# Gated wave-mixing scan with layer norms and top-two-of-eight expert routing

A Trainium2 kernel in raw Bass, and a series of changes to it. Each change is traced through the code, then its result is given.

Eight sequences of 512 rows are handled in two groups of four. For each group the tensor, scalar and vector engines run a nine-step scan that alternates phase matmuls in `F`, sine waves, mixing matmuls in `Z` and transposes in `T`, and then normalise and gate the rows. `route` turns each row's two picked experts into row positions, and `pool` sends the rows by indirect DMA into `sorted_x`, which holds 80 tiles of 128 rows. The tensor engine then runs each tile through its expert's gate, up and down matmuls, `pool` scatters the results to `y_tok`, and the vector engine adds the two results per row and normalises again. Counting semaphores order the engine blocks against each other, with DMA completions counted by 16.

## The inputs

The reference program's inputs, by name, type and shape:

~~~text
L0_attn_x: float32 [8, 512, 128]
L0_attn_attn_W: float32 [128, 256]
L0_attn_attn_b: float32 [256]
L0_attn_freq_W: float32 [256, 64]
L0_attn_freq_b: float32 [64]
L0_attn_out_W: float32 [128, 128]
L0_attn_out_b: float32 [128]
L0_attn_proj_W: float32 [128, 128]
L0_attn_proj_b: float32 [128]
L0_attn_identity: float32 [128]
L0_ffn_gate_w: float32 [8, 128]
L0_ffn_gate_up_proj: float32 [8, 1024, 128]
L0_ffn_down_proj: float32 [8, 128, 512]
~~~

## The kernel

This version passes the check below. Parts that the changes do not touch are left out, as marked.

~~~python
from contextlib import ExitStack
import concourse.bass as bass
from concourse import mybir
ALU = mybir.AluOpType
ACT = mybir.ActivationFunctionType
AX = mybir.AxisListType
F32 = mybir.dt.float32
F16 = mybir.dt.float16
BF16 = mybir.dt.bfloat16
I32 = mybir.dt.int32
U32 = mybir.dt.uint32
P = 128
NSEQ, LEN, C = 8, 512, 128
STEPS = 9
PAD = LEN // 2
CH = LEN // P
NT = NSEQ * CH
GROUPS = 2
SG, NTG = NSEQ // GROUPS, NT // GROUPS
E, HID = 8, 512
HC = HID // P
TOPK = 2
TG = NTG * TOPK + E
TILES = GROUPS * TG
ROW = C + 2
ITEMS = STEPS * SG
QUADS = TILES // 4
X_SCALE = 2.0 ** 10
W_TOP = 2.0 ** 14
EPS_MAX, EPS_LN = 1e-6, 1e-5
MAGIC = 1.5 * 2.0 ** 23
INV_TWO_PI = 0.15915494309189535
TWO_PI = 6.2831850
NEG = -3.0e38
def build(nc, x_rows, x_cols, attn_W, attn_bq, attn_bv, freq_W, freq_b, out_W, out_b, proj_W, proj_b,
          ident_col, gate_T, gu_T, dn_T, out):
    ctx = ExitStack()
    with ctx:
        def sb(name, shape, dt=F32):
            return ctx.enter_context(nc.sbuf_tensor(name, shape, dt))
        def ps(name, shape, dt=F32):
            return ctx.enter_context(nc.psum_tensor(name, shape, dt))
        def sem(name):
            return ctx.enter_context(nc.semaphore(name))
# ... lines 45 to 98 left out
        weight_raw = sb("weight_raw", [P, TOPK, NTG])
        wsum = sb("wsum", [P, NTG])
        tile_count = sb("tile_count", [P, NTG, E])
        ones_f = sb("ones_f", [P, NT])
        count_to = sb("count_to", [P, NTG, E])
        place = sb("place", [P, NTG, E])
        e_tiles = sb("e_tiles", [P, E])
        e_tiles_r = sb("e_tiles_r", [P, E])
        e_end = sb("e_end", [P, E])
        e_base = sb("e_base", [P, E])
        pos_f = sb("pos_f", [P, TOPK, NT])
        pos = sb("pos", [P, TOPK, NT], U32)
        tile_no = sb("tile_no", [1, TG, E])
        tile_ge = sb("tile_ge", [1, TG, E])
        tile_expert_f = sb("tile_expert_f", [1, TG])
        tile_expert = sb("tile_expert", [1, TILES], I32)
        send = sb("send", [P, NTG, TOPK, ROW])
        target = sb("target", [P, NT, TOPK], U32)
        row_tile = sb("row_tile", [P, 2, ROW])
        meta = sb("meta", [P, 4, 2])
        col_tile = sb("col_tile", [P, 2, 2, P], F16)
        act_gate = turns_rounded
        hidden = turns
        y_tile = sb("y_tile", [P, 4, C])
        y_back = waves[:, :, :].rearrange("p n (t k c) -> p n t k c", t=2, k=TOPK)
        y_sum = z_scaled[:, :, 0:2, :]
        stats2 = sb("stats2", [P, NT, 6])
        mean_var2 = sb("mean_var2", [P, NT, 2])
        std2 = sb("std2", [P, NT])
        rstd2 = sb("rstd2", [P, NT])
        eps_ln = sb("eps_ln", [P, 1])
        bank = [ps(f"bank{i}", [P, LEN]) for i in range(8)]
        F, Z, T = bank[0:2], bank[2:4], bank[4:6]
        sorted_x = nc.dram_tensor("sorted_x", [TILES * P, ROW], F32, kind="Internal").ap()
        y_tok = nc.dram_tensor("y_tok", [NT * P * TOPK + TILES * P, C], F32, kind="Internal").ap()
# ... lines 134 to 204 left out
        SMALL = 12
        @block.sync
        def _(sp):
            for dst, src in ((w_attn[:, :], attn_W), (b_q[:, :], attn_bq), (b_v[:, :], attn_bv),
                             (w_freq_raw[:, :, :], freq_W), (w_out[:, :], out_W), (w_proj[:, :], proj_W),
                             (w_gate[:, :], gate_T), (bias_row[:, 0, :], freq_b), (bias_row[:, 1, :], out_b),
                             (bias_row[:, 2, :], proj_b), (idc[:, :], ident_col)):
                sp.dma_start(dst, src).then_inc(loaded_small, 16)
            sp.dma_start(xT[:, :, :], x_cols.rearrange("c (t p) -> c t p", p=P)).then_inc(loaded_xT, 16)
            sp.dma_start(x1[:, :, :], x_rows).then_inc(loaded_rows, 16)
            sp.dma_start(w_raw[:, :, :], gu_T).then_inc(loaded_experts, 16)
            sp.dma_start(w_dn[:, :, :, :], dn_T).then_inc(loaded_experts, 16)
            def load_rows(i, k):
                if not isinstance(i, int) or i >= 2:
                    sp.wait_ge(row_turned, i - 1)
                    sp.wait_ge(meta_ready, i - 1)
                sp.dma_start(row_tile[:, k, :], sorted_x[bass.ds(i * P, P), :]).then_inc(row_loaded[k], 16)
            def load_y(pair, k, half):
                if half:
                    sp.wait_ge(y_summed, pair - 1)
                sp.dma_start(y_back[:, k, :, :, :],
                             y_tok[bass.ds(pair * 2 * P * TOPK, 2 * P * TOPK), :].rearrange(
                                 "(t p k) c -> p t k c", p=P, k=TOPK)).then_inc(y_fetched[k], 16)
            sp.wait_ge(sent, 16 * TOPK * NTG)
            for i in range(4):
                load_rows(i, i % 2)
            with sp.Fori(1, TG // 4) as quad:
                for r in range(4):
                    load_rows(quad * 4 + r, r % 2)
            sp.wait_ge(sent, 16 * TOPK * NT)
            with sp.Fori(TG // 4, TG // 4 + 2) as quad:
                for r in range(4):
                    load_rows(quad * 4 + r, r % 2)
            for r in range(4):
                sp.wait_ge(y_stored[r], 16 * (TG // 4))
            load_y(0, 0, False)
            load_y(1, 1, False)
            for r in range(4):
                load_rows((TG // 4 + 2) * 4 + r, r % 2)
            for r in range(4):
                load_rows((TG // 4 + 3) * 4 + r, r % 2)
            with sp.Fori(1, NTG // 4) as n:
                for k in range(2):
                    load_y(n * 2 + k, k, True)
                    for r in range(4):
                        load_rows((n * 2 + (k + TG // 4 + 2)) * 4 + r, r % 2)
            for r in range(4):
                sp.wait_ge(y_stored[r], 16 * QUADS)
            for pair in range(NTG // 2, NT // 2):
                load_y(pair, pair % 2, True)
            for b in range(NSEQ):
                sp.wait_ge(out_ready, (b + 1) * CH)
                sp.dma_start(out[b * LEN:(b + 1) * LEN, :].rearrange("(t p) c -> p t c", p=P),
                             x1[:, b * CH:(b + 1) * CH, :]).then_inc(out_stored, 16)
            sp.wait_ge(out_stored, 16 * NSEQ)
        @block.gpsimd
        def _(pool):
            nc.gpsimd.iota(iota_p[:, :], pattern=[[1, P]], base=0, channel_multiplier=-1,
                           allow_small_or_imprecise_dtypes=True).then_inc(iota_done, 1)
            nc.gpsimd.iota(tile_no[:, :, :], pattern=[[1, TG], [0, E]], base=0, channel_multiplier=0,
                           allow_small_or_imprecise_dtypes=True).then_inc(iota_done, 1)
            nc.gpsimd.iota(rank_key[:, :, :], pattern=[[0, NTG], [-1, E]], base=E, channel_multiplier=0,
                           allow_small_or_imprecise_dtypes=True).then_inc(iota_done, 1)
            nc.gpsimd.iota(target[:, :, :], pattern=[[P * TOPK, NT], [1, TOPK]], base=0,
                           channel_multiplier=TOPK).then_inc(target_ready, 1)
            pool.wait_ge(blank_ready, 1)
            slots = send[:, :, :, :].rearrange("p t k c -> p (t k) c")
            at, n = 0, 0
            while at < TILES:
                wide = min(NTG * TOPK, TILES - at)
                if n:
                    pool.wait_ge(filled, 16 * n)
                nc.gpsimd.iota(slots[:, 0:wide, C + 1:C + 2].bitcast(U32), pattern=[[P, wide], [0, 1]],
                               base=NT * P * TOPK + at * P, channel_multiplier=1).then_inc(send_step, 1)
                pool.wait_ge(send_step, n + 1)
                pool.dma_start(sorted_x[at * P:(at + wide) * P, :].rearrange("(t p) c -> p t c", p=P),
                               slots[:, 0:wide, :]).then_inc(filled, 16)
                at += wide
                n += 1
            pool.wait_ge(filled, 16 * n)
            pool.wait_ge(max_ready, 1)
            nc.gpsimd.partition_all_reduce(w_max_all[:, :], w_max[:, :], P, bass.bass_isa.ReduceOp.max)\
                .then_inc(max_all, 1)
            def send_rows(j, k):
                nc.gpsimd.indirect_dma_start(
                    out=sorted_x, out_offset=bass.IndirectOffsetOnAxis(ap=pos[:, k, j:j + 1], axis=0),
                    in_=send[:, j % NTG, k, :], in_offset=None).then_inc(sent, 16)
            def store_y(r):
                nc.gpsimd.indirect_dma_start(
                    out=y_tok, out_offset=bass.IndirectOffsetOnAxis(ap=meta[:, r, 1:2].bitcast(U32), axis=0),
                    in_=y_tile[:, r, :], in_offset=None).then_inc(y_stored[r], 16)
            pool.wait_ge(rows_ready, 1)
            for j in range(NTG):
                for k in range(TOPK):
                    send_rows(j, k)
            for e in range(E):
                pool.wait_ge(high_ready, 2 * (e + 1))
                nc.gpsimd.tensor_tensor(w_low[:, e, :], w_raw[:, e, :], w_high[:, e, :], ALU.subtract)\
                    .then_inc(low_ready, 1)
            pool.wait_ge(rows_ready, 2)
            later = [(j, k) for j in range(NTG, NT) for k in range(TOPK)]
            for n in range(4):
                send_rows(*later[n])
            at = 4
            for i in range(TG):
                for j, k in later[at:at + 1]:
                    send_rows(j, k)
                at += 1
                pool.wait_ge(y_ready, i + 1)
                store_y(i % 4)
            with pool.Fori(TG // 4, QUADS) as quad:
                for r in range(4):
                    pool.wait_ge(y_ready, quad * 4 + (r + 1))
                    pool.sem_inc(y_taken, 1)
                    store_y(r)
        @block.tensor
        def _(pe):
            pe.wait_ge(loaded_small, 16 * 11)
            pe.wait_ge(loaded_xT, 16)
            for b in range(NSEQ):
                if b >= 2:
                    pe.wait_ge(q_ready, b - 1)
                nc.tensor.matmul(F[b % 2][:, :], w_attn[:, 0:C], xT[:, b * CH:(b + 1) * CH, :],
                                 start=True, stop=True).then_inc(q0_done, 1)
            pe.wait_ge(q_ready, NSEQ)
            pe.wait_ge(consts_ready, 1)
            def angles(b, shift):
                k = b % 2
                nc.tensor.matmul(F[k][:, :], bias_split[:, 0, :], ones_bf[:, :], start=True, stop=False)
                nc.tensor.matmul(F[k][:, :], w_freq[:, 0, :], q[:, b, bass.ds(PAD - shift, LEN)], start=False, stop=False)
                nc.tensor.matmul(F[k][:, :], w_freq[:, 1, :], q[:, b, PAD:PAD + LEN],
                                 start=False, stop=True).then_inc(f_done, 1)
            def mix(b):
                k = b % 2
                nc.tensor.matmul(Z[k][:, :], ones_bf[:, 0:P], bias_split[:, 1:2, :].broadcast_to([P, CH, P]),
                                 start=True, stop=False, skip_group_check=True)
                for c in range(CH):
                    last = nc.tensor.matmul(Z[k][:, c * P:(c + 1) * P], waves[:, k, c * P:(c + 1) * P], w_out[:, :],
                                            start=False, stop=(c == CH - 1), skip_group_check=True)
                last.then_inc(z_done, 1)
            def turn(b):
                k = b % 2
                for c in range(CH):
                    last = nc.tensor.transpose(T[k][:, c * P:(c + 1) * P], z_scaled[:, k, c, :], identity[:, :])
                last.then_inc(turned, 1)
            def scan(g):
                first = g * ITEMS
                b0 = g * SG
                for b in range(SG):
                    m = first + b
                    if m >= 2:
                        pe.wait_ge(turns_ready, m - 1)
                    angles(b0 + b, 1)
                    if b >= 1:
                        pe.wait_ge(waves_ready, m)
                        if m >= 3:
                            pe.wait_ge(scaled, m - 2)
                        mix(b0 + b - 1)
                    if b >= 2:
                        pe.wait_ge(scaled, m - 1)
                        if m >= 4:
                            pe.wait_ge(q_ready, NSEQ + m - 3)
                        turn(b0 + b - 2)
                with pe.Fori(1, STEPS) as s:
                    for b in range(SG):
                        m = s * SG + (first + b)
                        pe.wait_ge(q_ready, m + (NSEQ - SG + 1))
                        pe.wait_ge(turns_ready, m - 1)
                        angles(b0 + b, 1 << s)
                        pe.wait_ge(waves_ready, m)
                        pe.wait_ge(scaled, m - 2)
                        mix(b0 + (b - 1) % SG)
                        pe.wait_ge(scaled, m - 1)
                        pe.wait_ge(q_ready, m + (NSEQ - 3))
                        turn(b0 + (b - 2) % SG)
                end = first + ITEMS
                pe.wait_ge(waves_ready, end)
                pe.wait_ge(scaled, end - 2)
                mix(b0 + SG - 1)
                for m in (end - 2, end - 1):
                    pe.wait_ge(scaled, m + 1)
                    pe.wait_ge(q_ready, NSEQ + m - 1)
                    turn(b0 + SG - (end - m))
            def values(b):
                if b % SG >= 2:
                    pe.wait_ge(gated_ready, b - 1)
                else:
                    pe.wait_ge(scaled, (b // SG + 1) * ITEMS)
                nc.tensor.matmul(Z[b % 2][:, :], w_attn[:, C:2 * C], xT[:, b * CH:(b + 1) * CH, :],
                                 start=True, stop=True).then_inc(v_done, 1)
            def project(b):
                k = b % 2
# ... lines 397 to 399 left out
                else:
                    pe.wait_ge(res_ready, b - 1)
                nc.tensor.matmul(F[k][:, :], ones_bf[:, 0:P], bias_split[:, 2:3, :].broadcast_to([P, CH, P]),
                                 start=True, stop=False, skip_group_check=True)
                for c in range(CH):
                    last = nc.tensor.matmul(F[k][:, c * P:(c + 1) * P], gated[:, k, c * P:(c + 1) * P], w_proj[:, :],
                                            start=False, stop=(c == CH - 1), skip_group_check=True)
                last.then_inc(proj_done, 1)
            def gate(b):
                pe.wait_ge(x1T_ready, b + 1)
                for c in range(CH):
                    j = b % SG * CH + c
                    last = nc.tensor.matmul(bank[6][:, j * E:(j + 1) * E], x1T[:, b % 2, c * P:(c + 1) * P], w_gate[:, :],
                                            start=True, stop=True, skip_group_check=True)
                last.then_inc(gate_read, 1)
            def norm_and_route(g):
                bs = range(g * SG, (g + 1) * SG)
# ... lines 417 to 419 left out
                    project(b)
                    if b + 2 in bs:
                        values(b + 2)
                pe.wait_ge(q_ready, NSEQ + (g + 1) * ITEMS)
                for b in bs:
                    pe.wait_ge(x1_ready, (b + 1) * CH)
                    if b >= 2:
                        pe.wait_ge(x1T_ready, b - 1)
                    for c in range(CH):
                        last = nc.tensor.transpose(T[b % 2][:, c * P:(c + 1) * P], x1[:, b * CH + c, :], identity[:, :])
                    last.then_inc(x1T_done, 1)
                    if b > bs[0]:
                        gate(b - 1)
                gate(bs[-1])
                pe.wait_ge(picked_ready, g + 1)
                nc.tensor.matmul(bank[7][:, 0:NTG * E], before[:, :], picked[:, :, :], start=True, stop=True,
                                 skip_group_check=True)\
                    .then_inc(counts_done, 1)
                nc.tensor.matmul(bank[7][:, NTG * E:2 * NTG * E], ones_bf[:, 0:P], picked[:, :, :], start=True,
                                 stop=True, skip_group_check=True)\
                    .then_inc(counts_done, 1)
            for g in range(GROUPS):
                scan(g)
                norm_and_route(g)
            pe.wait_ge(routed, GROUPS)
            pe.wait_ge(loaded_experts, 32)
            pe.wait_ge(high_ready, 2 * E)
            pe.wait_ge(low_ready, E)
            def turn_rows(i, k):
                pe.wait_ge(row_loaded[k], (i // 2 + 1) * 16 if isinstance(i, int) else (i - k) * 8 + 16)
                if not isinstance(i, int) or i >= 2:
                    pe.wait_ge(col_ready, i - 1)
                halves = row_tile[:, k, 0:C].bitcast(F16)
                to = bank[(4, 7)[k]][:, 0:P].bitcast(F16)
                nc.tensor.transpose(to[:, 0:P], halves[:, 0:P], identity_h[:, :])
                nc.tensor.transpose(to[:, P:2 * P], halves[:, P:2 * P], identity_h[:, :]).then_inc(row_turned, 1)
            def gate_up(k, e, half):
                for c in range(HC):
                    at = half * HID + c * P
                    to = bank[2 * half + k][:, c * P:(c + 1) * P]
                    high = w_high[:, bass.ds(e, 1), at:at + P].rearrange("p a n -> p (a n)")
                    low = w_low[:, bass.ds(e, 1), at:at + P].rearrange("p a n -> p (a n)")
                    nc.tensor.matmul(to, high, col_tile[:, k, 1, :], start=True, stop=False, skip_group_check=True)
                    nc.tensor.matmul(to, high, col_tile[:, k, 0, :], start=False, stop=False, skip_group_check=True)
                    last = nc.tensor.matmul(to, low, col_tile[:, k, 0, :], start=False, stop=True,
                                            skip_group_check=True)
                last.then_inc((gate_done, up_done)[half], 1)
            def down(i, k):
                e = expert_of(i)
                pe.wait_ge(hidden_ready, i + 1)
                if not isinstance(i, int) or i >= 2:
                    pe.wait_ge(y_ready, i - 1)
                for c in range(HC):
                    last = nc.tensor.matmul(bank[5 + k][:, 0:C], hidden[:, k, c * P:(c + 1) * P],
                                            w_dn[:, bass.ds(e, 1), c, :].rearrange("p a n -> p (a n)"),
                                            start=(c == 0), stop=(c == HC - 1))
                last.then_inc(y_done, 1)
            def expert_of(i):
                return pe.value_load(tile_expert[0:1, bass.ds(i, 1)], min_val=0, max_val=E - 1)
            def slot(i, k):
                if not isinstance(i, int) or i + 1 < TILES:
                    turn_rows(i + 1, 1 - k)
                e = expert_of(i)
                pe.wait_ge(col_ready, i + 1)
                if not isinstance(i, int) or i >= 2:
                    pe.wait_ge(act_ready, i - 1)
                gate_up(k, e, 0)
                if not isinstance(i, int) or i >= 2:
                    pe.wait_ge(hidden_ready, i - 1)
                gate_up(k, e, 1)
                if not isinstance(i, int) or i >= 1:
                    down(i - 1, 1 - k)
            pe.wait_ge(x1T_ready, NSEQ)
            turn_rows(0, 0)
            for i in range(4):
                slot(i, i % 2)
            with pe.Fori(1, QUADS - 1) as quad:
                for r in range(4):
                    slot(quad * 4 + r, r % 2)
            for i in range(TILES - 4, TILES):
                slot(i, i % 2)
            down(TILES - 1, 1)
        @block.scalar
        def _(act):
            act.wait_ge(loaded_small, 16 * 11)
            for b in range(NSEQ):
                act.wait_ge(q0_done, b + 1)
                nc.scalar.activation(q[:, b, PAD:PAD + LEN], F[b % 2][:, :], ACT.Identity,
                                     bias=b_q[:, 0:1]).then_inc(q_ready, 1)
            def round_turns(k):
                nc.scalar.activation(turns_rounded[:, k, :], F[k][:, :], ACT.Copy, bias=MAGIC).then_inc(rounded, 1)
            def wave(k):
                nc.scalar.activation(waves[:, k, :], turns[:, k, :], ACT.Sin, scale=-TWO_PI).then_inc(waves_ready, 1)
            def take_q(b):
                nc.scalar.activation(q[:, b, PAD:PAD + LEN], T[b % 2][:, :], ACT.Copy).then_inc(q_ready, 1)
            def scan(g):
                first = g * ITEMS
                b0 = g * SG
                for b in range(SG):
                    m = first + b
                    act.wait_ge(f_done, m + 1)
                    if m >= 2:
                        act.wait_ge(turns_ready, m - 1)
                    round_turns(b % 2)
                    if b >= 2:
                        act.wait_ge(turned, m - 1)
                        take_q(b0 + b - 2)
                    act.wait_ge(turns_ready, m + 1)
                    if m >= 2:
                        act.wait_ge(z_done, m - 1)
                    wave(b % 2)
                if g == 1:
                    act.wait_ge(scale_ready, 1)
                with act.Fori(1, STEPS) as s:
                    for b in range(SG):
                        m = s * SG + (first + b)
                        act.wait_ge(f_done, m + 1)
                        act.wait_ge(turns_ready, m - 1)
                        round_turns(b % 2)
                        act.wait_ge(turned, m - 1)
                        take_q(b0 + (b - 2) % SG)
                        act.wait_ge(turns_ready, m + 1)
                        act.wait_ge(z_done, m - 1)
                        if g == 1 and b == 3:
                            act.wait_ge(high_ready, s * 2 - 1)
                        wave(b % 2)
                        if g == 1 and b == 1:
                            raw = w_raw[:, bass.ds(s - 1, 1), :].rearrange("p a n -> p (a n)")
                            high = w_high[:, bass.ds(s - 1, 1), :].rearrange("p a n -> p (a n)")
                            nc.scalar.activation(high, raw, ACT.Copy, scale=w_scale[:, 0:1]).then_inc(high_ready, 1)
                        if g == 1 and b == 3:
                            raw = w_raw[:, bass.ds(s - 1, 1), :].rearrange("p a n -> p (a n)")
                            nc.scalar.activation(raw, raw, ACT.Copy, scale=w_scale[:, 0:1]).then_inc(high_ready, 1)
                for m in (first + ITEMS - 2, first + ITEMS - 1):
                    act.wait_ge(turned, m + 1)
                    take_q(b0 + SG - (first + ITEMS - m))
            def norm_and_route(g):
                t0, t1 = g * NTG, (g + 1) * NTG
                act.wait_ge(norm_step, t1 + g)
                nc.scalar.activation(std[:, t0:t1], mean_var[:, t0:t1, 1], ACT.Sqrt, bias=eps_ln[:, 0:1])\
# ... lines 560 to 566 left out
                nc.scalar.activation(probs[:, :, :], shifted[:, :, :], ACT.Exp).then_inc(exp_done, 1)
                act.wait_ge(filled if g == 0 else sent, 16 * 3 if g == 0 else 16 * TOPK * NTG)
                act.wait_ge(x1_ready, t1)
                for k in range(TOPK):
# ... lines 571 to 578 left out
            def silu(k):
                nc.scalar.activation(act_gate[:, k, :], bank[k][:, :], ACT.Silu, scale=unscale[:, 0:1])\
                    .then_inc(act_ready, 1)
            def take_y(i, r, again):
                act.wait_ge(y_done, i + 1)
                act.wait_ge(meta_ready, i + 1)
                if not isinstance(again, int) or again >= 1:
                    act.wait_ge(y_stored[r], again * 16)
                nc.scalar.activation(y_tile[:, r, :], bank[5 + r % 2][:, 0:C], ACT.Copy,
                                     scale=meta[:, r, 0:1]).then_inc(y_ready, 1)
            def slot(quad, r):
                i = quad * 4 + r
                act.wait_ge(gate_done, i + 1)
                if not isinstance(i, int) or i >= 2:
                    act.wait_ge(hidden_ready, i - 1)
                silu(r % 2)
                if not isinstance(i, int) or i >= 1:
                    take_y(i - 1, (r - 1) % 4, quad if r else quad - 1)
# ... lines 597 to 605 left out
            take_y(TILES - 1, 3, QUADS - 1)
            act.wait_ge(var_ready, NT)
            nc.scalar.activation(std2[:, :], mean_var2[:, :, 1], ACT.Sqrt, bias=eps_ln[:, 0:1]).then_inc(std2_ready, 1)
        @block.vector
        def _(dve):
            made = [0]
            def const(ins):
                made[0] += 1
                ins.then_inc(const_step, 1)
            def settle():
                dve.wait_ge(const_step, made[0])
            V = nc.vector
# ... lines 618 to 632 left out
            settle()
            for n in range(3):
                src = bias_f[:, :] if n == 0 else bias_row[:, n, :]
                const(V.tensor_copy(bias_split[0:1, n, :], src))
                settle()
                const(V.tensor_tensor(left[:, 0, :], src, bias_split[0:1, n, :], ALU.subtract))
                settle()
                const(V.tensor_copy(bias_split[32:33, n, :], left[:, 0, :]))
                settle()
                const(V.tensor_copy(left[:, 1, :], bias_split[32:33, n, :]))
                settle()
                const(V.tensor_tensor(left[:, 1, :], left[:, 0, :], left[:, 1, :], ALU.subtract))
                settle()
                const(V.tensor_copy(bias_split[64:65, n, :], left[:, 1, :]))
            settle()
            V.memset(w_max_e[:, :], 0.0).then_inc(consts_ready, 1)
            def take_turns(k):
                V.scalar_tensor_tensor(out=turns[:, k, :], in0=turns_rounded[:, k, :], scalar=-MAGIC,
                                       in1=F[k][:, :], op0=ALU.add, op1=ALU.subtract).then_inc(turns_ready, 1)
            def scale(m, k):
                z = Z[k][:, :].rearrange("p (t c) -> p t c", c=C)
                V.tensor_reduce(z_max[:, k, :], z, AX.X, ALU.max, apply_absolute_value=True).then_inc(scale_step, 1)
                dve.wait_ge(scale_step, m * 3 + 1)
                V.tensor_scalar(z_max_eps[:, k, :], z_max[:, k, :], EPS_MAX, None, ALU.add).then_inc(scale_step, 1)
                dve.wait_ge(scale_step, m * 3 + 2)
                V.reciprocal(z_inv[:, k, :], z_max_eps[:, k, :]).then_inc(scale_step, 1)
                dve.wait_ge(scale_step, m * 3 + 3)
                V.tensor_tensor(z_scaled[:, k, :, :], z, z_inv[:, k, :].unsqueeze(2).broadcast_to([P, CH, C]),
                                ALU.mult).then_inc(scaled, 1)
            def scan(g):
                first = g * ITEMS
                for b in range(SG):
                    m = first + b
                    dve.wait_ge(rounded, m + 1)
                    if m >= 2:
                        dve.wait_ge(waves_ready, m - 1)
                    take_turns(b % 2)
                    if b >= 1:
                        dve.wait_ge(z_done, m)
                        if m >= 3:
                            dve.wait_ge(turned, m - 2)
                        scale(m - 1, (b - 1) % 2)
                if g == 0:
                    dve.wait_ge(loaded_experts, 32)
                with dve.Fori(1, STEPS) as s:
                    for b in range(SG):
                        m = s * SG + (first + b)
                        dve.wait_ge(rounded, m + 1)
                        dve.wait_ge(waves_ready, m - 1)
                        take_turns(b % 2)
                        dve.wait_ge(z_done, m)
                        dve.wait_ge(turned, m - 2)
                        scale(m - 1, (b - 1) % 2)
                        if g == 0 and b == 0:
                            V.tensor_reduce(w_max_e[:, bass.ds(s - 1, 1)],
                                            w_raw[:, bass.ds(s - 1, 1), :].rearrange("p a n -> p (a n)"), AX.X,
                                            ALU.max, apply_absolute_value=True).then_inc(w_step, 1)
                end = first + ITEMS
                dve.wait_ge(z_done, end)
                dve.wait_ge(turned, end - 2)
                scale(end - 1, (SG - 1) % 2)
            def weight_scale():
                dve.wait_ge(w_step, E)
                V.tensor_reduce(w_max[:, :], w_max_e[:, :], AX.X, ALU.max).then_inc(max_ready, 1)
            def weight_scale_end():
                dve.wait_ge(max_all, 1)
                V.tensor_scalar(w_power[:, :].bitcast(I32), w_max_all[:, :].bitcast(I32), 0x7F800000, None,
                                ALU.bitwise_and).then_inc(w_step, 1)
                dve.wait_ge(w_step, E + 1)
                V.tensor_scalar(w_power[:, :], w_power[:, :], 2.0 ** -100, None, ALU.max).then_inc(w_step, 1)
                dve.wait_ge(w_step, E + 2)
                V.reciprocal(w_inv[:, :], w_power[:, :]).then_inc(w_step, 1)
                V.tensor_scalar(unscale[:, :], w_power[:, :], 1.0 / (W_TOP * X_SCALE), None, ALU.mult)\
                    .then_inc(w_step, 1)
                dve.wait_ge(w_step, E + 4)
                V.tensor_scalar(w_scale[:, :], w_inv[:, :], W_TOP, None, ALU.mult).then_inc(scale_ready, 1)
            step = [0]
            def link(ins):
                step[0] += 1
                ins.then_inc(route_step, 1)
                dve.wait_ge(route_step, step[0])
            def over_e(x):
                return x.unsqueeze(2).broadcast_to([P, NTG, E])
            def gate_q(b):
                dve.wait_ge(q_ready, NSEQ + (b // SG + 1) * ITEMS - SG + b % SG + 1)
                dve.wait_ge(v_done, b + 1)
                if b >= 2:
                    dve.wait_ge(proj_done, b - 1)
                V.scalar_tensor_tensor(out=gated[:, b % 2, :], in0=Z[b % 2][:, :], scalar=b_v[:, 0:1],
                                       in1=q[:, b, PAD:PAD + LEN], op0=ALU.add, op1=ALU.mult).then_inc(gated_ready, 1)
            def norm1(g):
                bs = range(g * SG, (g + 1) * SG)
# ... lines 725 to 727 left out
                for b in bs:
# ... lines 729 to 731 left out
                    rows = x1[:, b * CH:(b + 1) * CH, :].rearrange("p t c -> p (t c)")
                    V.tensor_tensor(rows, F[b % 2][:, :], rows, ALU.add).then_inc(res_ready, 1)
                    dve.wait_ge(res_ready, b + 1)
                    for j in range(b * CH, (b + 1) * CH):
                        V.bn_stats(stats[:, j, :], x1[:, j, :]).then_inc(stats_step, 1)
# ... lines 737 to 742 left out
                for j in range(t0, t1):
                    V.tensor_scalar(x1[:, j, :], x1[:, j, :], mean_var[:, j, 0:1], rstd[:, j:j + 1],
                                    ALU.subtract, ALU.mult).then_inc(x1_ready, 1)
            def choose(k, values):
                link(V.tensor_tensor(work[:, :, :], values, over_e(col[:, :]), ALU.is_equal))
                link(V.tensor_tensor(work[:, :, :], work[:, :, :], rank_key[:, :, :], ALU.mult))
                link(V.tensor_reduce(col[:, :], work[:, :, :], AX.X, ALU.max))
                link(V.tensor_tensor(pick[k][:, :, :], rank_key[:, :, :], over_e(col[:, :]), ALU.is_equal))
            def route(g):
# ... lines 752 to 763 left out
                choose(1, masked[:, :, :])
                V.tensor_tensor(picked[:, :, :], pick[0][:, :, :], pick[1][:, :, :], ALU.add).then_inc(picked_ready, 1)
                dve.wait_ge(high_sent, TOPK * g + 1)
                V.scalar_tensor_tensor(out=send[:, :, 0, C // 2:C].bitcast(F16), in0=x1[:, t0:t1, :], scalar=X_SCALE,
                                       in1=send[:, :, 0, 0:C // 2].bitcast(F16), op0=ALU.mult, op1=ALU.subtract)\
# ... lines 769 to 795 left out
                link(V.tensor_tensor(place[:, :, :], bank[7][:, 0:NTG * E].rearrange("p (t e) -> p t e", e=E),
                                     place[:, :, :], ALU.add))
                link(V.tensor_scalar(e_base[:, :], e_base[:, :], float(P), float(g * TG * P), ALU.mult, ALU.add))
                link(V.tensor_tensor(place[:, :, :], place[:, :, :],
                                     e_base[:, :].unsqueeze(1).broadcast_to([P, NTG, E]), ALU.add))
                for k in range(TOPK):
                    link(V.tensor_tensor(work[:, :, :], place[:, :, :], pick[k][:, :, :], ALU.mult))
                    link(V.tensor_reduce(pos_f[:, k, t0:t1], work[:, :, :], AX.X, ALU.add))
                dve.wait_ge(rows_step, g + 1)
                dve.wait_ge(moved, 2 * (g + 1))
                dve.wait_ge(high_sent, TOPK * (g + 1))
                V.tensor_copy(pos[:, :, t0:t1], pos_f[:, :, t0:t1]).then_inc(rows_ready, 1)
                link(V.tensor_tensor(tile_ge[:, :, :], tile_no[:, :, :],
                                     e_end[0:1, :].unsqueeze(1).broadcast_to([1, TG, E]), ALU.is_ge))
                link(V.tensor_reduce(tile_expert_f[:, :], tile_ge[:, :, :], AX.X, ALU.add))
                V.tensor_scalar(tile_expert[:, g * TG:(g + 1) * TG], tile_expert_f[:, :], float(E - 1), None,
                                ALU.min).then_inc(routed, 1)
                dve.wait_ge(routed, g + 1)
            for g in range(GROUPS):
                scan(g)
                if g == 0:
                    weight_scale()
                norm1(g)
                if g == 0:
                    weight_scale_end()
                route(g)
            def take_cols(i, k, r, again):
                dve.wait_ge(row_turned, i + 1)
                if not isinstance(i, int) or i >= 2:
                    dve.wait_ge(up_done, i - 1)
                V.tensor_copy(col_tile[:, k, :, :].rearrange("p a n -> p (a n)"),
                              bank[(4, 7)[k]][:, 0:P].bitcast(F16)).then_inc(col_ready, 1)
                if not isinstance(again, int) or again >= 1:
                    dve.wait_ge(y_stored[r], again * 16)
                V.tensor_copy(meta[:, r, :].bitcast(U32), row_tile[:, k, C:ROW].bitcast(U32)).then_inc(meta_ready, 1)
            def slot(quad, r, last=False):
                i = quad * 4 + r
                k = r % 2
                if not last:
                    take_cols(i + 1, 1 - k, (r + 1) % 4, quad if r < 3 else quad + 1)
                dve.wait_ge(act_ready, i + 1)
                dve.wait_ge(up_done, i + 1)
                if not isinstance(i, int) or i >= 2:
                    dve.wait_ge(y_done, i - 1)
                V.scalar_tensor_tensor(out=hidden[:, k, :], in0=bank[2 + k][:, :], scalar=unscale[:, 0:1],
                                       in1=act_gate[:, k, :], op0=ALU.mult, op1=ALU.mult).then_inc(hidden_ready, 1)
            def add_up(pair, k, fetched):
                dve.wait_ge(y_fetched[k], fetched * 16)
                V.tensor_tensor(y_sum[:, k, :, :], y_back[:, k, :, 0, :], y_back[:, k, :, 1, :], ALU.add)\
                    .then_inc(y_summed, 1)
                dve.wait_ge(y_summed, pair + 1)
                V.tensor_tensor(x1[:, bass.ds(pair * 2, 2), :], x1[:, bass.ds(pair * 2, 2), :], y_sum[:, k, :, :],
                                ALU.add).then_inc(merged, 1)
                dve.wait_ge(merged, pair + 1)
                for n in range(2):
                    V.bn_stats(stats2[:, bass.ds(pair * 2 + n, 1), :].rearrange("p a n -> p (a n)"),
                               x1[:, bass.ds(pair * 2 + n, 1), :].rearrange("p a n -> p (a n)"))\
                        .then_inc(stats2_ready, 1)
# ... lines 854 to 880 left out
            for j in range(NT):
                V.tensor_scalar(x1[:, j, :], x1[:, j, :], mean_var2[:, j, 0:1], rstd2[:, j:j + 1],
                                ALU.subtract, ALU.mult).then_inc(out_ready, 1)
def kernel(**inputs):
    import numpy as np
# ... lines 886 to 910 left out
    for name, v in host.items():
        v = np.ascontiguousarray(v)
        arrays[name] = v
        args.append(nc.dram_tensor(name, v.shape, mybir.dt.from_np(v.dtype), kind="ExternalInput").ap())
    out = nc.dram_tensor("out_rows", (NT * P, C), F32, kind="ExternalOutput").ap()
# ... lines 916 to 919 left out
~~~

## The check

Each version is built for the chip and then run in the instruction-level simulator with its race detector on. The run must end, and the outputs must be finite and agree with the reference within bounds. A version can fail by a data race (a PSUM bank conflict among them), a semaphore race, a deadlock, NaN or inf, wrong values, a read of memory that it has not written, or a refusal by the build. The simulator fills memory that was never written with NaN and refuses most reads of bytes that still belong to an earlier tile.

## Change 1, to the kernel above

~~~diff
--- before.py
+++ after.py
@@ -540,8 +540,6 @@
                         take_q(b0 + (b - 2) % SG)
                         act.wait_ge(turns_ready, m + 1)
                         act.wait_ge(z_done, m - 1)
-                        if g == 1 and b == 3:
-                            act.wait_ge(high_ready, s * 2 - 1)
                         wave(b % 2)
                         if g == 1 and b == 1:
                             raw = w_raw[:, bass.ds(s - 1, 1), :].rearrange("p a n -> p (a n)")
~~~

The change removes the scalar engine's wait on `high_ready` that stood before `wave` at `b == 3` in the second group's scan. Two things are to be checked: whether the activation that reads a `w_raw` slice into `w_high` is ordered as finished before the in-place write of that slice, and whether the counts of `high_ready` awaited by the other engines cover both activations of each expert.

At `b == 1` the scalar engine reads `raw` into `high`. At `b == 2` it issues `round_turns`, whose completion raises `rounded` to m + 1. The vector engine passes `dve.wait_ge(rounded, m + 1)`, runs `take_turns` and raises `turns_ready`, and the scalar engine stops at `act.wait_ge(turns_ready, m + 1)` before `wave`. The Trainium skill's PSUM page gives ScalarE a strict FIFO queue, so that `round_turns` ran behind the read of `raw`. The same exchange repeats at `b == 3`. Six activations and two round trips through the vector engine thus separate the read from the in-place write, and the read is over by then.

Eight trips, s = 1 to 8, raise `high_ready` twice each, to 16. Expert e belongs to trip e + 1, so its two increments are numbers 2e + 1 and 2e + 2, from one FIFO queue. `pool.wait_ge(high_ready, 2 * (e + 1))` therefore covers both before `w_low` is formed, and `pe.wait_ge(high_ready, 2 * E)` waits for all 16.

Verdict: it passes the check.

Result: the version passed the check.

## Change 2, to the kernel above

~~~diff
--- before.py
+++ after.py
@@ -111,7 +111,7 @@
         tile_no = sb("tile_no", [1, TG, E])
         tile_ge = sb("tile_ge", [1, TG, E])
         tile_expert_f = sb("tile_expert_f", [1, TG])
-        tile_expert = sb("tile_expert", [1, TILES], I32)
+        tile_at = sb("tile_at", [1, 1 + TILES], I32)
         send = sb("send", [P, NTG, TOPK, ROW])
         target = sb("target", [P, NT, TOPK], U32)
         row_tile = sb("row_tile", [P, 2, ROW])
@@ -453,52 +453,59 @@
                 to = bank[(4, 7)[k]][:, 0:P].bitcast(F16)
                 nc.tensor.transpose(to[:, 0:P], halves[:, 0:P], identity_h[:, :])
                 nc.tensor.transpose(to[:, P:2 * P], halves[:, P:2 * P], identity_h[:, :]).then_inc(row_turned, 1)
-            def gate_up(k, e, half):
+            def gate_up(k, at, half):
                 for c in range(HC):
-                    at = half * HID + c * P
                     to = bank[2 * half + k][:, c * P:(c + 1) * P]
-                    high = w_high[:, bass.ds(e, 1), at:at + P].rearrange("p a n -> p (a n)")
-                    low = w_low[:, bass.ds(e, 1), at:at + P].rearrange("p a n -> p (a n)")
-                    nc.tensor.matmul(to, high, col_tile[:, k, 1, :], start=True, stop=False, skip_group_check=True)
-                    nc.tensor.matmul(to, high, col_tile[:, k, 0, :], start=False, stop=False, skip_group_check=True)
-                    last = nc.tensor.matmul(to, low, col_tile[:, k, 0, :], start=False, stop=True,
+                    here = bass.ds(at + (half * HID + c * P), P)
+                    nc.tensor.matmul(to, highs[:, here], col_tile[:, k, 1, :], start=True, stop=False,
+                                     skip_group_check=True)
+                    nc.tensor.matmul(to, highs[:, here], col_tile[:, k, 0, :], start=False, stop=False,
+                                     skip_group_check=True)
+                    last = nc.tensor.matmul(to, lows[:, here], col_tile[:, k, 0, :], start=False, stop=True,
                                             skip_group_check=True)
                 last.then_inc((gate_done, up_done)[half], 1)
-            def down(i, k):
-                e = expert_of(i)
+            def down(i, k, at):
                 pe.wait_ge(hidden_ready, i + 1)
                 if not isinstance(i, int) or i >= 2:
                     pe.wait_ge(y_ready, i - 1)
                 for c in range(HC):
                     last = nc.tensor.matmul(bank[5 + k][:, 0:C], hidden[:, k, c * P:(c + 1) * P],
-                                            w_dn[:, bass.ds(e, 1), c, :].rearrange("p a n -> p (a n)"),
+                                            downs[:, bass.ds(at + c * C, C)],
                                             start=(c == 0), stop=(c == HC - 1))
                 last.then_inc(y_done, 1)
-            def expert_of(i):
-                return pe.value_load(tile_expert[0:1, bass.ds(i, 1)], min_val=0, max_val=E - 1)
-            def slot(i, k):
-                if not isinstance(i, int) or i + 1 < TILES:
-                    turn_rows(i + 1, 1 - k)
-                e = expert_of(i)
-                pe.wait_ge(col_ready, i + 1)
-                if not isinstance(i, int) or i >= 2:
-                    pe.wait_ge(act_ready, i - 1)
-                gate_up(k, e, 0)
-                if not isinstance(i, int) or i >= 2:
-                    pe.wait_ge(hidden_ready, i - 1)
-                gate_up(k, e, 1)
-                if not isinstance(i, int) or i >= 1:
-                    down(i - 1, 1 - k)
+            highs = w_high[:, :, :].rearrange("p e n -> p (e n)")
+            lows = w_low[:, :, :].rearrange("p e n -> p (e n)")
+            downs = w_dn[:, :, :, :].rearrange("p e a n -> p (e a n)")
+            places = [pe.alloc_register(f"place{n}") for n in range(5)]
+            def load_places(quad):
+                pe.reg_load(places, tile_at[0:1, bass.ds(quad * 4, 5)])
+            def quad_slots(quad):
+                at = [pe.snap(x, min_val=0, max_val=(E - 1) * HC * C, out_of_modulus=HC * C) for x in places]
+                for r in range(4):
+                    i, k = quad * 4 + r, r % 2
+                    if not isinstance(i, int) or i + 1 < TILES:
+                        turn_rows(i + 1, 1 - k)
+                    up_at = pe.snap(at[r + 1] * 2)
+                    pe.wait_ge(col_ready, i + 1)
+                    if not isinstance(i, int) or i >= 2:
+                        pe.wait_ge(act_ready, i - 1)
+                    gate_up(k, up_at, 0)
+                    if not isinstance(i, int) or i >= 2:
+                        pe.wait_ge(hidden_ready, i - 1)
+                    gate_up(k, up_at, 1)
+                    if r == 3 and not (isinstance(i, int) and i == TILES - 1):
+                        load_places(quad + 1)
+                    if not isinstance(i, int) or i >= 1:
+                        down(i - 1, 1 - k, at[r])
+                return at[4]
             pe.wait_ge(x1T_ready, NSEQ)
+            load_places(0)
             turn_rows(0, 0)
-            for i in range(4):
-                slot(i, i % 2)
+            quad_slots(0)
             with pe.Fori(1, QUADS - 1) as quad:
-                for r in range(4):
-                    slot(quad * 4 + r, r % 2)
-            for i in range(TILES - 4, TILES):
-                slot(i, i % 2)
-            down(TILES - 1, 1)
+                quad_slots(quad)
+            last_at = quad_slots(QUADS - 1)
+            down(TILES - 1, 1, last_at)
         @block.scalar
         def _(act):
             act.wait_ge(loaded_small, 16 * 11)
@@ -645,7 +652,7 @@
                 settle()
                 const(V.tensor_copy(bias_split[64:65, n, :], left[:, 1, :]))
             settle()
-            V.memset(w_max_e[:, :], 0.0).then_inc(consts_ready, 1)
+            V.memset(tile_at[:, 0:1], 0).then_inc(consts_ready, 1)
             def take_turns(k):
                 V.scalar_tensor_tensor(out=turns[:, k, :], in0=turns_rounded[:, k, :], scalar=-MAGIC,
                                        in1=F[k][:, :], op0=ALU.add, op1=ALU.subtract).then_inc(turns_ready, 1)
@@ -808,8 +815,8 @@
                 link(V.tensor_tensor(tile_ge[:, :, :], tile_no[:, :, :],
                                      e_end[0:1, :].unsqueeze(1).broadcast_to([1, TG, E]), ALU.is_ge))
                 link(V.tensor_reduce(tile_expert_f[:, :], tile_ge[:, :, :], AX.X, ALU.add))
-                V.tensor_scalar(tile_expert[:, g * TG:(g + 1) * TG], tile_expert_f[:, :], float(E - 1), None,
-                                ALU.min).then_inc(routed, 1)
+                V.tensor_scalar(tile_at[:, 1 + g * TG:1 + (g + 1) * TG], tile_expert_f[:, :], float(E - 1), float(HC * C),
+                                ALU.min, ALU.mult).then_inc(routed, 1)
                 dve.wait_ge(routed, g + 1)
             for g in range(GROUPS):
                 scan(g)
~~~

The change stores weight offsets in `tile_at`, loads five per quad into the `places` registers, and replaces the memset of `w_max_e` with one of `tile_at[:, 0:1]`. Two things are to be checked: whether `at[r]`, used by `down` after `load_places(quad + 1)`, still holds the offset of the tile being finished, and whether every entry of `w_max_e` is written before `weight_scale` reads it.

`load_places(quad)` reads entries `quad * 4` to `quad * 4 + 4` of `tile_at`. Tile n's offset is in entry n + 1, so `at[r]` belongs to tile `quad * 4 + r - 1`, the `i - 1` that `down` finishes. `quad_slots` takes all five values with `pe.snap` at its top. `load_places(quad + 1)` rewrites only the `places` registers, and `down` uses the snapped `at[3]`, so the offset holds. The last call returns `at[4]`, entry 80, for tile 79. Entry 0 is set ahead of `consts_ready` and entries 1 to 80 ahead of `routed` 2; the tensor engine waits for both. Offsets are multiples of 512 up to 3584, inside the range given.

In group 0 `dve.Fori(1, STEPS)` makes eight trips. At `b == 0` each reduces one expert into `w_max_e[:, bass.ds(s - 1, 1)]`, columns 0 to 7, and raises `w_step`. `weight_scale` starts with `dve.wait_ge(w_step, E)`, that is 8, so every column is written before it is read. `consts_ready` still gets its one increment.

Verdict: it passes the check.

Result: the version passed the check.

## Change 3, on top of change 2

~~~diff
--- before.py
+++ after.py
@@ -652,7 +652,7 @@
                 settle()
                 const(V.tensor_copy(bias_split[64:65, n, :], left[:, 1, :]))
             settle()
-            V.memset(tile_at[:, 0:1], 0).then_inc(consts_ready, 1)
+            V.memset(w_max_e[:, :], 0.0).then_inc(consts_ready, 1)
             def take_turns(k):
                 V.scalar_tensor_tensor(out=turns[:, k, :], in0=turns_rounded[:, k, :], scalar=-MAGIC,
                                        in1=F[k][:, :], op0=ALU.add, op1=ALU.subtract).then_inc(turns_ready, 1)
~~~

The change makes the vector engine's last constant memset, which increments `consts_ready`, clear `w_max_e` instead of `tile_at[:, 0:1]`. Two things are to be checked: whether every word of `tile_at` that `load_places(0)` reads has been written by then, and whether the value that `quad_slots(0)` snaps from `places[0]` keeps to the range and modulus given to `pe.snap`.

`tile_at` has 1 + 80 words. `route` writes `tile_at[:, 1 + g * TG:1 + (g + 1) * TG]`, which is words 1 to 40 for group 0 and 41 to 80 for group 1. In the version it starts from, word 0 came from the memset that now clears `w_max_e`. `load_places(0)` reads `tile_at[0:1, bass.ds(0, 5)]`, words 0 to 4. The waits ahead of it, `routed` at 2 and `consts_ready` at 1, are both met, but they now cover words 1 to 80 only. The load therefore takes four written words and one, word 0, that was never written.

Word 0 goes to `places[0]`, and `quad_slots(0)` snaps it as a multiple of 512 between 0 and 3584, which no write now ensures. That comes after the load, where the version already breaks. In quad 0 `gate_up` uses `at[1]` to `at[4]`, and `down` is skipped at i = 0, so `at[0]` forms no address there. No matmul of that quad takes its address from word 0; the broken rule is the simulator's, on reading unwritten memory.

Verdict: it reads memory that it has not written, or goes out of bounds.

Result: the version read memory that it had not written, or went out of bounds.

~~~text
RuntimeError: Attempt to read data for sbuf tensor tile_at (id: 76) accessed memory that's partially uninitialized
~~~
